# A change to a kernel

A Trainium2 kernel in Tile for eight cores. Each change is traced through the code before it is run; then its result is given, and at the end why.

## The inputs

From the reference program:

~~~python
kernel_name = 'mk_xattn_ffn_d1_seqx_r8_f92dd9'
~~~

The reference program's inputs, by name, type and shape, before any split over the cores:

~~~text
x: bfloat16 [64, 64, 128]
ctx_1024: bfloat16 [64, 64, 128]
L0_xattn_Wq: bfloat16 [128, 128]
L0_xattn_bq: bfloat16 [128]
L0_xattn_Wk: bfloat16 [128, 128]
L0_xattn_bk: bfloat16 [128]
L0_xattn_Wv: bfloat16 [128, 128]
L0_xattn_bv: bfloat16 [128]
L0_xattn_Wo: bfloat16 [128, 128]
L0_xattn_bo: bfloat16 [128]
L0_ffn_gate_w: bfloat16 [8, 128]
L0_ffn_W1: bfloat16 [8, 128, 128]
L0_ffn_b1: bfloat16 [8, 128]
L0_ffn_W2: bfloat16 [8, 128, 128]
L0_ffn_b2: bfloat16 [8, 128]
~~~

## The kernel

This version passes the check below.

~~~python
import numpy as np
from concourse import bass, mybir
from concourse.libnrt import (
    PhysicalAddress,
    get_dma_mask_from_physical,
    logical_to_physical_core_id,
)
CH = ("core_a", "core_b", "hbm")
BF = mybir.dt.bfloat16
F32 = mybir.dt.float32
I32 = mybir.dt.int32
ALU = mybir.AluOpType
ACT = mybir.ActivationFunctionType
AX = mybir.AxisListType
ENG = mybir.EngineType
CAP = 640.0
EPS = 1e-5
SC = float(1.0 / np.sqrt(np.float32(8.0)))
QMAX = 10.0
KMAX = 17.0
def input_shard_spec():
    return {"x": (CH, None, None), "ctx_1024": (CH, None, None)}
def _consts():
    p = np.arange(128)
    cols = [
        ((p % 32) // 8)[:, None] == np.arange(4)[None, :],
        (p // 8)[:, None] == np.arange(16)[None, :],
        ((p // 8)[:, None] == np.arange(16)[None, :]) * (KMAX / QMAX) ** 2,
        ((p % 32) // 2)[:, None] == np.arange(2)[None, :],
        np.eye(128) - 1.0 / 128,
        (p % 32 % 2)[:, None] == (p // 64)[None, :],
    ]
    return np.ascontiguousarray(np.concatenate([np.asarray(c, np.float32) for c in cols], axis=1))
def kernel(tc, ins, outs):
    nc = tc.nc
    table = _consts()
    ctab = nc.inline_tensor(table.astype(mybir.dt.np(BF)), name="ctab")
    with (
        tc.sbuf_pool(name="sb", bufs=1) as sb,
        tc.psum_pool(name="ps", bufs=1) as ps,
    ):
        with tc.manual_schedule(engines={ENG.PE, ENG.Activation, ENG.DVE, ENG.SP}):
            body(tc, sb, ps, ins, outs[0], ctab, table.shape[1])
def body(tc, sb, ps, ins, out, ctab, ncols):
    nc = tc.nc
    T = lambda shape, dt, name: sb.tile(shape, dt, name=name)
    S2 = lambda name: ps.tile([128, 2, 512], F32, name=name, tag="s", bufs=2)
    M = lambda shape, dt, name: ps.tile(shape, dt, name=name, tag="m", bufs=3)
    P = lambda shape, dt, name: ps.tile(shape, dt, name=name, tag="p", bufs=1)
    xt = T([128, 2, 2, 128], BF, "xt")
    ct = T([128, 2, 2, 128], BF, "ct")
    cst = T([128, ncols], BF, "cst")
    wn = T([128, 4, 128], BF, "wn")
    rows = T([128, 3, 128], BF, "rows")
    brow = T([128, 136], BF, "brow")
    gn = T([8, 128], BF, "gn")
    w1 = T([128, 8, 128], BF, "w1")
    w2 = T([128, 8, 128], BF, "w2")
    b1r = T([8, 128], BF, "b1r")
    b2r = T([8, 128], BF, "b2r")
    ones = T([128, 256], BF, "ones")
    ident = T([128, 128], BF, "ident")
    vmp = T([128, 8, 16, 9], BF, "vmp")
    thr = T([1, 9], F32, "thr")
    wgt = T([1, 9], F32, "wgt")
    mhalf = T([128, 4], F32, "mhalf")
    exw = T([128, 2], F32, "exw")
    idg = T([128, 136], BF, "idg")
    nc.vector.memset(mhalf[:], -0.5)
    nc.vector.memset(rows[:], 0.0)
    nc.gpsimd.memset(brow[:], 0.0)
    nc.vector.memset(ones[:], 1.0)
    nc.vector.memset(vmp[:], 0.0)
    for b in range(2):
        nc.vector.memset(vmp[64 * b : 64 * b + 64, :, b::2, 8:9], 1.0)
    nc.gpsimd.memset(ident[:], 0.0)
    nc.gpsimd.affine_select(
        out=ident[:], in_=ident[:], compare_op=ALU.not_equal, fill=1.0, base=0, pattern=[[-1, 128]], channel_multiplier=1
    )
    nc.gpsimd.dma_start(out=rows[0:1, 2, :], in_=ins["L0_xattn_bv"][:].unsqueeze(0))
    nc.gpsimd.dma_start(out=brow[0:1, 0:128], in_=ins["L0_xattn_bo"][:].unsqueeze(0))
    nc.gpsimd.memset(thr[:, 0:8], CAP + 0.5)
    nc.gpsimd.memset(thr[:, 8:9], 1023.5)
    nc.gpsimd.memset(wgt[:, 0:8], 1.0)
    nc.gpsimd.memset(wgt[:, 8:9], 16.0)
    tok = lambda a: a.rearrange("b s d -> (b s) d").rearrange("(u p i) d -> p u i d", p=128, i=2)
    row = lambda n: ins["L0_xattn_" + n][:].unsqueeze(0)
    nc.sync.dma_start(out=xt[:], in_=tok(ins["x"]))
    nc.scalar.dma_start(out=ct[:], in_=tok(ins["ctx_1024"]))
    nc.scalar.activation(out=exw[:, 0:1], in_=mhalf[:, 0:1], func=ACT.Exp)
    nc.sync.dma_start(out=wn[:, 1, :], in_=ins["L0_xattn_Wk"][:, :])
    nc.scalar.dma_start(out=wn[:, 0, :], in_=ins["L0_xattn_Wq"][:, :])
    nc.sync.dma_start(out=rows[0:1, 0, :], in_=row("bk"))
    nc.scalar.dma_start(out=wn[:, 2, :], in_=ins["L0_xattn_Wv"][:, :])
    nc.sync.dma_start(out=cst[:], in_=ctab[:, :])
    nc.sync.dma_start(out=rows[0:1, 1, :], in_=row("bq"))
    nc.sync.dma_start(out=wn[:, 3, :], in_=ins["L0_xattn_Wo"][:, :])
    nc.sync.dma_start(out=gn[:], in_=ins["L0_ffn_gate_w"][:, :])
    nc.sync.dma_start(out=w1[:], in_=ins["L0_ffn_W1"].rearrange("e h f -> h e f"))
    nc.sync.dma_start(out=w2[:], in_=ins["L0_ffn_W2"].rearrange("e f h -> f e h"))
    nc.sync.dma_start(out=b1r[:], in_=ins["L0_ffn_b1"][:, :])
    nc.sync.dma_start(out=b2r[:], in_=ins["L0_ffn_b2"][:, :])
    maskh = cst[:, 0:4]
    hm = [cst[:, 4:20], cst[:, 20:36]]
    maskj = cst[:, 36:38]
    cen = cst[:, 38:166]
    selh = cst[:, 166:294]
    def bmaj(t, u):
        return t[:].rearrange("d (u c i p) -> d u i c p", u=2, c=4, i=2)[:, u]
    half = lambda a: a.rearrange("d i (c p) -> d i c p", c=4)
    st = T([128, 4, 6], F32, "st")
    mv = T([128, 4, 2], F32, "mv")
    ve = T([128, 4], F32, "ve")
    rstd = T([128, 4], F32, "rstd")
    ctT = T([128, 512], BF, "ctT")
    wT = T([128, 2, 128], BF, "wT")
    wvo = T([128, 264], BF, "wvo")
    wvT, wox = wvo[:, 0:128], wvo[:, 128:264]
    kT = T([128, 512], BF, "kT")
    qT = T([128, 512], BF, "qT")
    kx = T([128, 8, 4, 64], BF, "kx")
    xn = T([128, 4, 128], BF, "xn")
    xnT = T([128, 512], BF, "xnT")
    lo, hi = slice(0, 256), slice(256, 512)
    xT = T([128, 4, 128], BF, "xT")
    bcol = T([128, 1], F32, "bcol")
    boc = T([128, 1], BF, "boc")
    gT = T([128, 8], BF, "gT")
    def stats(u):
        ts = (2 * u, 2 * u + 1)
        for t in ts:
            nc.vector.bn_stats(out=st[:, t, :], in_=xt[:, u, t % 2, :])
        for t in ts:
            nc.vector.bn_aggr(out=mv[:, t, :], in_=st[:, t, :])
        c = slice(2 * u, 2 * u + 2)
        nc.vector.tensor_scalar(out=ve[:, c], in0=mv[:, c, 1], scalar1=EPS, scalar2=None, op0=ALU.add)
        nc.gpsimd.tensor_tensor(out=rstd[:, c], in0=ve[:, c], in1=mhalf[:, c], op=ALU.pow)
    def norm(t):
        nc.vector.tensor_scalar(
            out=xn[:, t, :], in0=xt[:, t // 2, t % 2, :],
            scalar1=mv[:, t, 0:1], scalar2=rstd[:, t : t + 1], op0=ALU.subtract, op1=ALU.mult,
        )
    def maskk(u):
        for h in range(4):
            nc.vector.tensor_scalar(
                out=kx[:, 4 * u : 4 * u + 4, h, :],
                in0=kT[:, 256 * u : 256 * u + 256].rearrange("p (c k) -> p c k", c=4),
                scalar1=maskh[:, h : h + 1], scalar2=None, op0=ALU.mult,
            )
    def wtrans(k, dst):
        nc.tensor.transpose(dst, wn[:, k, :], ident[:])
    def bias(dst, k):
        nc.tensor.matmul(dst, lhsT=rows[:, k, :], rhs=ones[:], start=True, stop=False)
    def proj(dst, k, rhs):
        nc.tensor.matmul(dst, lhsT=wT[:, k, :], rhs=rhs, start=False, stop=True)
    stats(0)
    stats(1)
    bank = lambda t, n: t.bitcast(BF)[:, 0 : 128 * n].rearrange("p (t d) -> p t d", d=128)
    px = P([128, 4, 128], BF, "px")
    for t in range(4):
        nc.tensor.transpose(px[:, t, :], xt[:, t // 2, t % 2, :], ident[:])
    pc = bank(S2("s_c")[:, 0, :], 4)
    for t in range(4):
        nc.tensor.transpose(pc[:, t, :], ct[:, t // 2, t % 2, :], ident[:])
    s_w = S2("s_w")
    pwk, pwq, pwv = (bank(s_w[:, k, 128 * j : 128 * j + 128], n) for k, j, n in ((0, 0, 1), (0, 2, 1), (1, 0, 2)))
    pb = s_w[:, 1, 256:258]
    nc.tensor.transpose(pwk[:, 0, :], wn[:, 1, :], ident[:])
    nc.scalar.copy(out=bmaj(ctT, 0), in_=half(pc[:, 0:2, :]))
    nc.scalar.copy(out=wT[:, 1, :], in_=pwk[:, 0, :])
    nc.scalar.copy(out=bmaj(ctT, 1), in_=half(pc[:, 2:4, :]))
    nc.scalar.copy(out=xT[:, 0:2, :], in_=px[:, 0:2, :])
    pk = [M([128, 256], F32, f"pk{u}") for u in range(2)]
    bias(pk[0][:], 0)
    bias(pk[1][:], 0)
    norm(0)
    norm(1)
    proj(pk[0][:], 1, ctT[:, lo])
    nc.scalar.copy(out=kT[:, lo], in_=pk[0][:])
    nc.tensor.transpose(pwq[:, 0, :], wn[:, 0, :], ident[:])
    nc.vector.tensor_copy(out=wT[:, 0, :], in_=pwq[:, 0, :])
    pn = [M([128, 2, 128], BF, "pn0")]
    for t in (0, 1):
        nc.tensor.transpose(pn[0][:, t, :], xn[:, t, :], ident[:])
    proj(pk[1][:], 1, ctT[:, hi])
    nc.scalar.copy(out=bmaj(xnT, 0), in_=half(pn[0][:]))
    nc.scalar.copy(out=kT[:, hi], in_=pk[1][:])
    maskk(0)
    pq = [M([128, 256], F32, "pq0")]
    bias(pq[0][:], 1)
    proj(pq[0][:], 0, xnT[:, lo])
    nc.tensor.matmul(pb[:, 0:1], lhsT=rows[:, 2, :], rhs=ones[:, 0:1], start=True, stop=True)
    nc.tensor.matmul(pb[:, 1:2], lhsT=brow[:, 0:128], rhs=ones[:, 0:1], start=True, stop=True)
    for k in range(2):
        nc.tensor.transpose(pwv[:, k, :], wn[:, 2 + k, :], ident[:])
    nc.scalar.copy(out=wvo[:, 0:256], in_=pwv.rearrange("p t d -> p (t d)"))
    nc.scalar.copy(out=qT[:, lo], in_=pq[0][:])
    norm(2)
    norm(3)
    nc.vector.tensor_copy(out=bcol[:], in_=pb[:, 0:1])
    nc.vector.tensor_copy(out=boc[:], in_=pb[:, 1:2])
    maskk(1)
    pv = M([128, 8, 8, 8], F32, "pv")
    for p in range(2):
        for n in range(8):
            nc.tensor.matmul(
                pv[64 * p : 64 * p + 64, n], lhsT=ctT[:, 64 * n : 64 * n + 64],
                rhs=wvT.rearrange("e (j p d) -> e p j d", p=2, d=8)[:, p], start=True, stop=True,
            )
    def evac_v(p, copy):
        r = slice(64 * p, 64 * p + 64)
        copy(out=vmp[r, :, p::2, 0:8], in_=pv[r])
    evac_v(0, nc.scalar.copy)
    evac_v(1, nc.vector.tensor_copy)
    pt = [T([128, 4, 512], BF, f"pt{u}") for u in range(2)]
    def scoresT(u, tiles):
        for v in range(2):
            for b in range(2):
                for j in range(2):
                    for g, (s, k) in tiles.items():
                        r = slice(32 * g, 32 * g + 32)
                        n = 4 * u + 2 * v + b
                        o = 256 * v + 128 * b + 64 * j
                        nc.tensor.matmul(
                            s[:, k, o : o + 64],
                            lhsT=kx[r, n, 2 * j : 2 * j + 2, :].rearrange("p h k -> p (h k)"),
                            rhs=qT[r, 64 * n : 64 * n + 64], start=True, stop=True,
                        )
    def expo(dst, src):
        nc.scalar.activation(out=dst, in_=src, func=ACT.Exp, scale=SC)
    def expn(u, v, gp, s):
        c = slice(256 * v, 256 * v + 256)
        expo(pt[u][:, 2 * gp : 2 * gp + 2, c], s[:, :, c])
    def values(po, src, vm, gs):
        for g in gs:
            for j in range(2):
                for b in range(2):
                    o = 128 * b + 64 * j
                    h = 4 * g + 2 * j
                    nc.tensor.matmul(
                        po[64 * b : 64 * b + 64, h : h + 2, :].rearrange("p h d -> p (h d)"),
                        lhsT=src(g)[:, o : o + 64],
                        rhs=vm[:, b, h : h + 2, :].rearrange("p h d -> p (h d)"), start=True, stop=True,
                    )
    def scale(po, rec, on, h0, h1):
        h = slice(h0, h1)
        nc.vector.reciprocal(out=rec[:, h, :], in_=po[:, h, 8:9])
        nc.vector.tensor_tensor(
            out=on[:, h, :], in0=po[:, h, 0:8], in1=rec[:, h, :].to_broadcast([128, h1 - h0, 8]), op=ALU.mult
        )
    def transposed(on, pot):
        nc.tensor.transpose(pot, on[:].rearrange("p h d -> p (h d)"), ident[:])
    imaj = lambda a: a.rearrange("d (i b p) -> d b i p", i=2, b=2)
    bmj = lambda a: a.rearrange("d (b i p) -> d b i p", b=2, i=2)
    x1b = [T([128, 256], BF, f"x1b{u}") for u in range(2)]
    lg = T([128, 4, 8], F32, "lg")
    mx = T([128, 4, 8], F32, "mx")
    sel = T([128, 4, 8], BF, "sel")
    def residual(u, p1):
        for i in range(2):
            nc.tensor.matmul(p1[:, i, :], lhsT=xT[:, 2 * u + i, :], rhs=idg[:], start=(i == 0), stop=False)
        nc.tensor.matmul(
            p1[:], lhsT=ones[:, 0:128], rhs=brow[:].unsqueeze(1).to_broadcast([128, 2, 136]), start=False, stop=False
        )
    def project(n, p1, oT):
        r = slice(64 * (n % 2), 64 * (n % 2) + 64)
        for i in range(2):
            nc.tensor.matmul(p1[r, i, :], lhsT=oT[:, 64 * i : 64 * i + 64], rhs=wox, start=False, stop=(i == 1))
    def logits(n, p1):
        u, r = n // 2, slice(64 * (n % 2), 64 * (n % 2) + 64)
        nc.vector.tensor_copy(out=lg[r, 2 * u : 2 * u + 2, :], in_=p1[r, :, 128:136])
    def route(u):
        for i in range(2):
            nc.vector.max(out=mx[:, 2 * u + i, :], in_=lg[:, 2 * u + i, :])
        nc.vector.tensor_tensor(
            out=sel[:, 2 * u : 2 * u + 2, :], in0=lg[:, 2 * u : 2 * u + 2, :],
            in1=mx[:, 2 * u : 2 * u + 2, 1:2].to_broadcast([128, 2, 8]), op=ALU.is_ge,
        )
    cnt = T([1, 9], F32, "cnt")
    sq = [T([128, 512], BF, f"sq{k}") for k in range(2)]
    nmax = T([128, 1], F32, "nmax")
    okh = T([128, 1], BF, "okh")
    nc.gpsimd.tensor_tensor(out=sq[0][:], in0=kT[:], in1=kT[:], op=ALU.mult)
    def bound():
        pn2 = M([128, 2, 4, 16], F32, "pn2")
        for k in range(2):
            for t in range(4):
                nc.tensor.matmul(
                    pn2[:, k, t, :], lhsT=sq[k][:, 128 * t : 128 * t + 128], rhs=hm[k], start=True, stop=True
                )
        nc.vector.tensor_reduce(out=nmax[:], in_=pn2[:], axis=AX.XYZ, op=ALU.max)
        nc.vector.tensor_scalar(out=okh[:], in0=nmax[:], scalar1=KMAX * KMAX, scalar2=None, op0=ALU.is_le)
    rec = [T([128, 16, 1], F32, f"rec{n}") for n in range(4)]
    on = [T([128, 16, 8], BF, f"on{n}") for n in range(4)]
    oT = [T([128, 128], BF, f"oT{n}") for n in range(4)]
    pair = lambda n: vmp[:, 2 * n : 2 * n + 2]
    probs = lambda n: lambda g: pt[n // 2][:, g, 256 * (n % 2) : 256 * (n % 2) + 256]
    s0 = [S2("s00"), S2("s01")]
    scoresT(0, {g: (s0[g // 2], g % 2) for g in range(4)})
    nc.scalar.copy(out=xT[:, 2:4, :], in_=px[:, 2:4, :])
    pn.append(M([128, 2, 128], BF, "pn1"))
    for t in (2, 3):
        nc.tensor.transpose(pn[1][:, t - 2, :], xn[:, t, :], ident[:])
    nc.vector.tensor_copy(out=bmaj(xnT, 1), in_=half(pn[1][:]))
    pq.append(M([128, 256], F32, "pq1"))
    bias(pq[1][:], 1)
    pg = P([128, 8], BF, "pg")
    nc.tensor.transpose(pg[:], gn[:], ident[0:8, 0:8])
    nc.vector.tensor_copy(out=gT[:], in_=pg[:])
    proj(pq[1][:], 0, xnT[:, hi])
    nc.vector.tensor_copy(out=qT[:, hi], in_=pq[1][:])
    nc.gpsimd.tensor_copy(out=idg[:, 0:128], in_=ident[:])
    nc.gpsimd.tensor_tensor(out=sq[1][:], in0=qT[:], in1=qT[:], op=ALU.mult)
    acc, po = {}, {}
    def pairs(n):
        acc[n] = M([128, 512], F32, f"acc{n}")
        po[n] = acc[n][:, 0:144].rearrange("p (h d) -> p h d", d=9)
    pp = {}
    def biased(act, out, in_):
        if act:
            nc.scalar.activation(out=out, in_=in_, func=ACT.Identity, bias=bcol[:, 0:1])
        else:
            nc.vector.tensor_scalar(out=out, in0=in_, scalar1=bcol[:, 0:1], scalar2=None, op0=ALU.add)
    def head(n):
        pot = acc[n][:, 256:320].bitcast(BF)
        transposed(on[n], pot)
        biased(n == 2, imaj(oT[n][:]), bmj(pot))
    def res(u):
        pp[u] = P([128, 2, 136], F32, f"p1{u}")
        residual(u, pp[u])
    def tail(n):
        u, r = n // 2, slice(64 * (n % 2), 64 * (n % 2) + 64)
        p1 = pp[u]
        project(n, p1, oT[n])
        xo = x1b[u][r, :].rearrange("p (i d) -> p i d", i=2)
        if n == 3:
            nc.scalar.copy(out=xo[:, 0, :], in_=p1[r, 0, 0:128])
            nc.vector.tensor_copy(out=xo[:, 1, :], in_=p1[r, 1, 0:128])
        elif n == 2:
            nc.scalar.copy(out=xo, in_=p1[r, :, 0:128])
        else:
            nc.vector.tensor_copy(out=xo, in_=p1[r, :, 0:128])
        logits(n, p1)
    expn(0, 0, 0, s0[0])
    expn(0, 0, 1, s0[1])
    expn(0, 1, 0, s0[0])
    expn(0, 1, 1, s0[1])
    pairs(0)
    values(po[0], probs(0), pair(0), range(4))
    pg2 = P([128, 8], F32, "pg2")
    nc.tensor.matmul(pg2[:], lhsT=cen, rhs=gT[:], start=True, stop=True)
    nc.vector.tensor_copy(out=idg[:, 128:136], in_=pg2[:])
    s1 = [S2("s10"), S2("s11")]
    for gp in range(2):
        scoresT(1, {2 * gp + k: (s1[gp], k) for k in range(2)})
    expn(1, 0, 0, s1[0])
    expn(1, 0, 1, s1[1])
    scale(po[0], rec[0], on[0], 0, 16)
    pg3 = P([128, 16], F32, "pg3")
    nc.tensor.matmul(pg3[:, 0:8], lhsT=wn[:, 3, :], rhs=idg[:, 128:136], start=True, stop=True)
    nc.tensor.matmul(pg3[0:1, 8:16], lhsT=boc[:], rhs=idg[:, 128:136], start=True, stop=True)
    nc.vector.tensor_copy(out=wox[:, 128:136], in_=pg3[:, 0:8])
    nc.vector.tensor_copy(out=brow[0:1, 128:136], in_=pg3[0:1, 8:16])
    pairs(1)
    values(po[1], probs(1), pair(1), range(4))
    scale(po[1], rec[1], on[1], 0, 16)
    expn(1, 1, 0, s1[0])
    expn(1, 1, 1, s1[1])
    head(0)
    res(0)
    pairs(2)
    values(po[2], probs(2), pair(2), range(4))
    head(1)
    scale(po[2], rec[2], on[2], 0, 16)
    tail(0)
    pairs(3)
    values(po[3], probs(3), pair(3), range(2))
    tail(1)
    scale(po[3], rec[3], on[3], 0, 8)
    values(po[3], probs(3), pair(3), range(2, 4))
    scale(po[3], rec[3], on[3], 8, 16)
    head(2)
    res(1)
    head(3)
    tail(2)
    bound()
    tail(3)
    route(0)
    route(1)
    every = [T([128, 8, 256], BF, f"every{u}") for u in range(2)]
    allc = T([1, 8, 9], F32, "allc")
    def counts(n=""):
        pcn = P([1, 9], F32, "pcn" + n)
        nc.tensor.matmul(pcn[:, 8:9], lhsT=okh[:], rhs=ones[:, 0:1], start=True, stop=True)
        for t in range(4):
            nc.tensor.matmul(pcn[:, 0:8], lhsT=ones[:, 0:1], rhs=sel[:, t, :], start=(t == 0), stop=(t == 3))
        nc.vector.tensor_copy(out=cnt[:], in_=pcn[:])
    counts()
    ov = out.rearrange("b s d -> (b s) d").rearrange("(r u p i) d -> u p r (i d)", r=8, u=2, i=2)
    with tc.collective(
        replica_groups=[list(range(8))], shared_outs=[every[0][:], every[1][:], allc[:]], sems=5
    ) as cc:
        for arm in tc.SwitchCoreId([ENG.Pool, ENG.SP], n=512):
            r = arm.logical % 8
            phys = lambda k: logical_to_physical_core_id(arm.logical - r + k, arm.node_id_4)
            tgt = PhysicalAddress.from_phys(phys(0), node_id=arm.node_id_4)
            mask = get_dma_mask_from_physical(int(arm) % 128, phys(0))
            sl = lambda n: slice(64 * (n % 2), 64 * (n % 2) + 64)
            if r != 0:
                for n in range(4):
                    cc.remote_dma(
                        every[n // 2][sl(n), r, :], x1b[n // 2][sl(n), :], remote_sem=cc.sems[n],
                        pid=tgt.pnc, routing_id=tgt.rid, dma_engine_mask=mask,
                    )
            if r == 0:
                tot = sum(bin(get_dma_mask_from_physical(phys(k), phys(0))).count("1") for k in range(1, 8))
                for n in range(4):
                    nc.sync.dma_start(out=ov[n // 2, sl(n), 0], in_=x1b[n // 2][sl(n), :])
                    cc.wait_inc(cc.sems[n], tot, acquire=[every[n // 2][sl(n)]])
                    nc.sync.dma_start(out=ov[n // 2, sl(n), 1:8], in_=every[n // 2][sl(n), 1:8])
        inc = cc.remote_dma_broadcast_einops(allc[:], cnt[:], remote_sem=cc.sems[4], repeat="R p e -> S p R e")
        cc.wait_inc(cc.sems[4], inc, acquire=[allc[:]])
    tot9 = T([1, 9], F32, "tot9")
    code = T([1, 1], I32, "code")
    def total(src):
        nc.vector.tensor_reduce(out=tot9[:], in_=src.rearrange("p r e -> p e r"), axis=AX.X, op=ALU.add)
    total(allc[:])
    flag = T([1, 9], F32, "flag")
    nc.vector.tensor_tensor(out=flag[:], in0=tot9[:], in1=thr[:], op=ALU.is_lt)
    nc.vector.tensor_tensor(out=flag[:], in0=flag[:], in1=wgt[:], op=ALU.mult)
    with nc.allow_low_precision(reason="small integers"):
        nc.vector.tensor_reduce(out=code[:], in_=flag[:], axis=AX.X, op=ALU.add)
    need = nc.values_load(
        code[:], min_val=0, max_val=24, skip_runtime_bounds_check_because="a sum of eight flags and one flag of 16"
    )
    def guarded():
        qc = T([128, 128], BF, "g_q")
        kc = T([128, 2, 4, 64], BF, "g_k")
        vc = T([128, 2, 16, 9], BF, "g_v")
        mexp = T([128, 4, 32], BF, "g_mexp")
        mx2 = T([128, 2, 128], BF, "g_mx2")
        ptc = T([128, 4, 256], BF, "g_pt")
        grec = T([128, 16, 1], F32, "g_rec")
        gon = T([128, 16, 8], BF, "g_on")
        goT = T([128, 4, 128], BF, "g_oT")
        nc.vector.memset(mexp[:], 0.0)
        with tc.For_i(0, 4, 1) as n:
            nc.vector.tensor_copy(out=qc[:], in_=qT[:, bass.ds(n * 128, 128)])
            nc.vector.tensor_copy(out=kc[:], in_=kx[:, bass.ds(n * 2, 2)])
            nc.vector.tensor_copy(out=vc[:], in_=vmp[:, bass.ds(n * 2, 2)])
            for g in range(4):
                r = slice(32 * g, 32 * g + 32)
                s = M([128, 4, 64], F32, f"g_s{g}")
                for b in range(2):
                    nc.tensor.matmul(
                        s[64 * b : 64 * b + 64], lhsT=qc[r, 64 * b : 64 * b + 64], rhs=kc[r, b], start=True, stop=True
                    )
                nc.vector.tensor_reduce(out=mexp[:, g, 0:4], in_=s[:], axis=AX.X, op=ALU.max, negate=True)
            pm = M([128, 128], BF, "g_pm")
            nc.tensor.transpose(pm[:], mexp[:].rearrange("p g h -> p (g h)"), ident[:])
            for j in range(2):
                nc.vector.tensor_scalar(out=mx2[:, j, :], in0=pm[:], scalar1=maskj[:, j : j + 1], scalar2=None, op0=ALU.mult)
            po = P([128, 16, 9], F32, "g_po")
            for g in range(4):
                r = slice(32 * g, 32 * g + 32)
                s = M([128, 256], F32, f"g_st{g}")
                nc.tensor.matmul(
                    s[:], lhsT=selh[r, :], rhs=mx2[r].rearrange("p j (b q) -> p b j q", b=2), start=True, stop=False
                )
                for b in range(2):
                    for j in range(2):
                        o = 128 * b + 64 * j
                        nc.tensor.matmul(
                            s[:, o : o + 64], lhsT=kc[r, b, 2 * j : 2 * j + 2, :].rearrange("p h k -> p (h k)"),
                            rhs=qc[r, 64 * b : 64 * b + 64], start=False, stop=(b == 1 and j == 1),
                        )
                expo(ptc[:, g, :], s[:])
            values(po, lambda g: ptc[:, g, :], vc[:], range(4))
            scale(po, grec, gon, 0, 16)
            pt_ = M([128, 128], BF, "g_pot")
            transposed(gon, pt_[:])
            biased(False, goT[:, bass.ds(n, 1), :].rearrange("d n (i b p) -> d (n b) i p", i=2, b=2), bmj(pt_[:]))
        for u in range(2):
            p = P([128, 2, 136], F32, f"g_p1{u}")
            residual(u, p)
            for n in (2 * u, 2 * u + 1):
                project(n, p, goT[:, n, :])
            nc.vector.tensor_copy(out=x1b[u][:].rearrange("p (i d) -> p i d", i=2), in_=p[:, :, 0:128])
            for n in (2 * u, 2 * u + 1):
                logits(n, p)
        route(0)
        route(1)
        counts("g")
        again = T([1, 8, 9], F32, "g_allc")
        with tc.collective(replica_groups=[list(range(8))], shared_outs=[again[:]], sems=1) as cc:
            inc = cc.remote_dma_broadcast_einops(again[:], cnt[:], remote_sem=cc.sems[0], repeat="R p e -> S p R e")
            cc.wait_inc(cc.sems[0], inc, acquire=[again[:]])
        total(again[:])
    with tc.If(need > 0):
        with tc.If(need > 15):
            guarded()
        ffn(tc, T, M, P, S2, x1b, lg, mx, sel, tot9[:, 0:8], ident, ones, w1, w2, b1r, b2r, out)
def ffn(tc, T, M, P, S2, x1b, lg, mx, sel, tot8, ident, ones, w1, w2, b1r, b2r, out):
    nc = tc.nc
    tile = lambda t: x1b[t // 2][:, 128 * (t % 2) : 128 * (t % 2) + 128]
    st = T([128, 4, 6], F32, "f_st")
    mv = T([128, 4, 2], F32, "f_mv")
    for t in range(4):
        nc.vector.bn_stats(out=st[:, t, :], in_=tile(t))
    for t in range(4):
        nc.vector.bn_aggr(out=mv[:, t, :], in_=st[:, t, :])
    ve = T([128, 4], F32, "f_ve")
    nc.vector.tensor_scalar(out=ve[:], in0=mv[:, :, 1], scalar1=EPS, scalar2=None, op0=ALU.add)
    rstd = T([128, 4], F32, "f_rstd")
    nc.scalar.activation(out=ve[:], in_=ve[:], func=ACT.Ln)
    nc.scalar.activation(out=rstd[:], in_=ve[:], func=ACT.Exp, scale=-0.5)
    xn = T([128, 4, 128], BF, "f_xn")
    for t in range(4):
        nc.vector.tensor_scalar(
            out=xn[:, t, :], in0=tile(t), scalar1=mv[:, t, 0:1], scalar2=rstd[:, t : t + 1],
            op0=ALU.subtract, op1=ALU.mult,
        )
    pn = M([128, 4, 128], BF, "f_pn")
    for t in range(4):
        nc.tensor.transpose(pn[:, t, :], xn[:, t, :], ident[:])
    xnT = T([128, 4, 128], BF, "f_xnT")
    nc.scalar.copy(out=xnT[:], in_=pn[:])
    pb = M([128, 8], BF, "f_pb")
    nc.tensor.transpose(pb[:], b1r[:], ident[0:8, 0:8])
    b1c = T([128, 8], F32, "f_b1c")
    nc.vector.tensor_copy(out=b1c[:], in_=pb[:])
    sh = T([128, 4, 8], F32, "f_sh")
    nc.vector.tensor_tensor(out=sh[:], in0=lg[:], in1=mx[:, :, 0:1].to_broadcast([128, 4, 8]), op=ALU.subtract)
    nc.vector.tensor_tensor(out=sh[:], in0=sh[:], in1=rstd[:].unsqueeze(2).to_broadcast([128, 4, 8]), op=ALU.mult)
    ex = T([128, 4, 8], F32, "f_ex")
    nc.scalar.activation(out=ex[:], in_=sh[:], func=ACT.Exp)
    sm = T([128, 4, 1], F32, "f_sm")
    nc.vector.tensor_reduce(out=sm[:], in_=ex[:], axis=AX.X, op=ALU.add)
    nc.vector.reciprocal(out=sm[:], in_=sm[:])
    nc.vector.tensor_tensor(out=ex[:], in0=ex[:], in1=sm[:].to_broadcast([128, 4, 8]), op=ALU.mult)
    nc.vector.tensor_tensor(out=ex[:], in0=ex[:], in1=sel[:], op=ALU.mult)
    keep = T([1, 8], BF, "f_keep")
    nc.vector.tensor_scalar(out=keep[:], in0=tot8, scalar1=CAP, scalar2=None, op0=ALU.is_le)
    pkp = M([128, 8], F32, "f_pkp")
    nc.tensor.matmul(pkp[:], lhsT=ones[0:1, 0:128], rhs=keep[:], start=True, stop=True)
    keepb = T([128, 1, 8], F32, "f_keepb")
    nc.vector.tensor_copy(out=keepb[:, 0, :], in_=pkp[:])
    comb = T([128, 4, 8], BF, "f_comb")
    nc.vector.tensor_tensor(out=comb[:], in0=ex[:], in1=keepb[:].to_broadcast([128, 4, 8]), op=ALU.mult)
    pct = M([8, 4, 128], BF, "f_pct")
    for t in range(4):
        nc.tensor.transpose(pct[:, t, :], comb[:, t, :], ident[:])
    cT = T([8, 4, 128], BF, "f_cT")
    nc.vector.tensor_copy(out=cT[:], in_=pct[:])
    pick = T([8, 8, 128], BF, "f_pick")
    nc.vector.tensor_copy(out=pick[:], in_=ident[0:8, 0:8].unsqueeze(2).to_broadcast([8, 8, 128]))
    hs = T([128, 8, 512], BF, "f_hs")
    for e in range(8):
        z = S2(f"f_z{e}")[:, 0, :]
        nc.tensor.matmul(z, lhsT=w1[:, e, :], rhs=xnT[:].rearrange("d t p -> d (t p)"), start=True, stop=True)
        h = T([128, 512], BF, f"f_h{e}")
        nc.scalar.activation(out=h[:], in_=z, func=ACT.Relu, bias=b1c[:, e : e + 1])
        cb = S2(f"f_cb{e}")[:, 0, :]
        nc.tensor.matmul(cb, lhsT=pick[:, e, :], rhs=cT[:].rearrange("e t p -> e (t p)"), start=True, stop=True)
        nc.vector.tensor_tensor(out=hs[:, e, :], in0=cb, in1=h[:], op=ALU.mult)
    py = S2("f_py")[:, 0, :]
    nc.tensor.matmul(py, lhsT=b2r[:], rhs=cT[:].rearrange("e t p -> e (t p)"), start=True, stop=False)
    for e in range(8):
        nc.tensor.matmul(py, lhsT=w2[:, e, :], rhs=hs[:, e, :], start=False, stop=(e == 7))
    yT = T([128, 512], BF, "f_yT")
    nc.scalar.copy(out=yT[:], in_=py)
    pyt = M([128, 4, 128], BF, "f_pyt")
    for t in range(4):
        nc.tensor.transpose(pyt[:, t, :], yT[:, 128 * t : 128 * t + 128], ident[:])
    res = T([128, 512], BF, "f_res")
    for u in range(2):
        nc.vector.tensor_tensor(
            out=res[:, 256 * u : 256 * u + 256], in0=pyt[:, 2 * u : 2 * u + 2, :].rearrange("p t d -> p (t d)"),
            in1=x1b[u][:], op=ALU.add,
        )
    full = T([128, 8, 512], BF, "f_full")
    with tc.collective(replica_groups=[list(range(8))], shared_outs=[full[:]], sems=1) as cc:
        inc = cc.remote_dma_broadcast_einops(full[:], res[:], remote_sem=cc.sems[0], repeat="R p f -> S p R f")
        cc.wait_inc(cc.sems[0], inc, acquire=[full[:]])
    for u in range(2):
        nc.sync.dma_start(
            out=out.rearrange("b s d -> (b s) d").rearrange("(r u p i) d -> u p r (i d)", r=8, u=2, i=2)[u],
            in_=full[:, :, 256 * u : 256 * u + 256],
        )
~~~

## The check

Each version is built for the chip and then run in the instruction-level simulator with its race detector on. The run must end, and the outputs must be finite and agree with the reference within bounds. A version can fail by a data race, a semaphore race, a deadlock, NaN or inf, wrong values, a read of memory that it has not written, or a refusal by the build. The simulator fills memory that was never written with NaN and refuses most reads of bytes that still belong to an earlier tile. Tile gives a tile its slot at its first write; tiles of one tag take their slots in the order in which the code first writes them, while other ready work may be reordered; a deadlock over slots is found when the kernel is built. The race detector takes semaphore waits and drains, with what follows from them, as order. Queue order serves between TensorE's matmuls and transposes, except in the row-tile case below; on another engine it does not order a compute instruction's write after an earlier compute instruction's read, whatever the distance. It also counts as data races, when nothing orders them, two engines on one PSUM bank and 32-partition quadrant, reads included; two matmuls from different row tiles of one tiling mode into one bank and quadrant; and two Pool instructions in which different Q7 cores both read or both write the same 16 partitions, the cores being counted from each operand's start partition. A wait on an engine's compute instruction covers its earlier compute instructions. Most reads of SBUF or PSUM bytes last written under another tensor's name are refused, padding included.

## Change 1, to the kernel above

~~~diff
--- before.py
+++ after.py
@@ -185,33 +185,20 @@
     proj(pk[1][:], 1, ctT[:, hi])
     nc.scalar.copy(out=bmaj(xnT, 0), in_=half(pn[0][:]))
     nc.scalar.copy(out=kT[:, hi], in_=pk[1][:])
+    nc.scalar.copy(out=xT[:, 2:4, :], in_=px[:, 2:4, :])
     maskk(0)
     pq = [M([128, 256], F32, "pq0")]
     bias(pq[0][:], 1)
     proj(pq[0][:], 0, xnT[:, lo])
+    nc.scalar.copy(out=qT[:, lo], in_=pq[0][:])
     nc.tensor.matmul(pb[:, 0:1], lhsT=rows[:, 2, :], rhs=ones[:, 0:1], start=True, stop=True)
     nc.tensor.matmul(pb[:, 1:2], lhsT=brow[:, 0:128], rhs=ones[:, 0:1], start=True, stop=True)
     for k in range(2):
         nc.tensor.transpose(pwv[:, k, :], wn[:, 2 + k, :], ident[:])
     nc.scalar.copy(out=wvo[:, 0:256], in_=pwv.rearrange("p t d -> p (t d)"))
-    nc.scalar.copy(out=qT[:, lo], in_=pq[0][:])
     norm(2)
     norm(3)
-    nc.vector.tensor_copy(out=bcol[:], in_=pb[:, 0:1])
-    nc.vector.tensor_copy(out=boc[:], in_=pb[:, 1:2])
     maskk(1)
-    pv = M([128, 8, 8, 8], F32, "pv")
-    for p in range(2):
-        for n in range(8):
-            nc.tensor.matmul(
-                pv[64 * p : 64 * p + 64, n], lhsT=ctT[:, 64 * n : 64 * n + 64],
-                rhs=wvT.rearrange("e (j p d) -> e p j d", p=2, d=8)[:, p], start=True, stop=True,
-            )
-    def evac_v(p, copy):
-        r = slice(64 * p, 64 * p + 64)
-        copy(out=vmp[r, :, p::2, 0:8], in_=pv[r])
-    evac_v(0, nc.scalar.copy)
-    evac_v(1, nc.vector.tensor_copy)
     pt = [T([128, 4, 512], BF, f"pt{u}") for u in range(2)]
     def scoresT(u, tiles):
         for v in range(2):
@@ -260,7 +247,7 @@
         for i in range(2):
             nc.tensor.matmul(p1[:, i, :], lhsT=xT[:, 2 * u + i, :], rhs=idg[:], start=(i == 0), stop=False)
         nc.tensor.matmul(
-            p1[:], lhsT=ones[:, 0:128], rhs=brow[:].unsqueeze(1).to_broadcast([128, 2, 136]), start=False, stop=False
+            p1, lhsT=ones[:, 0:128], rhs=brow[:].unsqueeze(1).to_broadcast([128, 2, 136]), start=False, stop=False
         )
     def project(n, p1, oT):
         r = slice(64 * (n % 2), 64 * (n % 2) + 64)
@@ -297,20 +284,41 @@
     probs = lambda n: lambda g: pt[n // 2][:, g, 256 * (n % 2) : 256 * (n % 2) + 256]
     s0 = [S2("s00"), S2("s01")]
     scoresT(0, {g: (s0[g // 2], g % 2) for g in range(4)})
-    nc.scalar.copy(out=xT[:, 2:4, :], in_=px[:, 2:4, :])
     pn.append(M([128, 2, 128], BF, "pn1"))
     for t in (2, 3):
         nc.tensor.transpose(pn[1][:, t - 2, :], xn[:, t, :], ident[:])
     nc.vector.tensor_copy(out=bmaj(xnT, 1), in_=half(pn[1][:]))
+    nc.vector.tensor_copy(out=bcol[:], in_=pb[:, 0:1])
+    nc.vector.tensor_copy(out=boc[:], in_=pb[:, 1:2])
     pq.append(M([128, 256], F32, "pq1"))
     bias(pq[1][:], 1)
     pg = P([128, 8], BF, "pg")
     nc.tensor.transpose(pg[:], gn[:], ident[0:8, 0:8])
     nc.vector.tensor_copy(out=gT[:], in_=pg[:])
     proj(pq[1][:], 0, xnT[:, hi])
+    pg2 = P([128, 8], F32, "pg2")
+    nc.tensor.matmul(pg2[:], lhsT=cen, rhs=gT[:], start=True, stop=True)
+    nc.vector.tensor_copy(out=idg[:, 128:136], in_=pg2[:])
     nc.vector.tensor_copy(out=qT[:, hi], in_=pq[1][:])
     nc.gpsimd.tensor_copy(out=idg[:, 0:128], in_=ident[:])
     nc.gpsimd.tensor_tensor(out=sq[1][:], in0=qT[:], in1=qT[:], op=ALU.mult)
+    pv = M([128, 8, 8, 8], F32, "pv")
+    for p in range(2):
+        for n in range(8):
+            nc.tensor.matmul(
+                pv[64 * p : 64 * p + 64, n], lhsT=ctT[:, 64 * n : 64 * n + 64],
+                rhs=wvT.rearrange("e (j p d) -> e p j d", p=2, d=8)[:, p], start=True, stop=True,
+            )
+    def evac_v(p, copy):
+        r = slice(64 * p, 64 * p + 64)
+        copy(out=vmp[r, :, p::2, 0:8], in_=pv[r])
+    pg3 = P([128, 16], F32, "pg3")
+    nc.tensor.matmul(pg3[:, 0:8], lhsT=wn[:, 3, :], rhs=idg[:, 128:136], start=True, stop=True)
+    nc.tensor.matmul(pg3[0:1, 8:16], lhsT=boc[:], rhs=idg[:, 128:136], start=True, stop=True)
+    nc.vector.tensor_copy(out=wox[:, 128:136], in_=pg3[:, 0:8])
+    nc.vector.tensor_copy(out=brow[0:1, 128:136], in_=pg3[0:1, 8:16])
+    evac_v(0, nc.vector.tensor_copy)
+    evac_v(1, nc.vector.tensor_copy)
     acc, po = {}, {}
     def pairs(n):
         acc[n] = M([128, 512], F32, f"acc{n}")
@@ -321,13 +329,11 @@
             nc.scalar.activation(out=out, in_=in_, func=ACT.Identity, bias=bcol[:, 0:1])
         else:
             nc.vector.tensor_scalar(out=out, in0=in_, scalar1=bcol[:, 0:1], scalar2=None, op0=ALU.add)
+    pots = {}
     def head(n):
-        pot = acc[n][:, 256:320].bitcast(BF)
+        pot = pots[n % 2]
         transposed(on[n], pot)
-        biased(n == 2, imaj(oT[n][:]), bmj(pot))
-    def res(u):
-        pp[u] = P([128, 2, 136], F32, f"p1{u}")
-        residual(u, pp[u])
+        biased(n < 3, imaj(oT[n][:]), bmj(pot))
     def tail(n):
         u, r = n // 2, slice(64 * (n % 2), 64 * (n % 2) + 64)
         p1 = pp[u]
@@ -336,57 +342,45 @@
         if n == 3:
             nc.scalar.copy(out=xo[:, 0, :], in_=p1[r, 0, 0:128])
             nc.vector.tensor_copy(out=xo[:, 1, :], in_=p1[r, 1, 0:128])
-        elif n == 2:
+        else:
             nc.scalar.copy(out=xo, in_=p1[r, :, 0:128])
-        else:
-            nc.vector.tensor_copy(out=xo, in_=p1[r, :, 0:128])
-        logits(n, p1)
     expn(0, 0, 0, s0[0])
     expn(0, 0, 1, s0[1])
     expn(0, 1, 0, s0[0])
     expn(0, 1, 1, s0[1])
-    pairs(0)
-    values(po[0], probs(0), pair(0), range(4))
-    pg2 = P([128, 8], F32, "pg2")
-    nc.tensor.matmul(pg2[:], lhsT=cen, rhs=gT[:], start=True, stop=True)
-    nc.vector.tensor_copy(out=idg[:, 128:136], in_=pg2[:])
     s1 = [S2("s10"), S2("s11")]
     for gp in range(2):
         scoresT(1, {2 * gp + k: (s1[gp], k) for k in range(2)})
-    expn(1, 0, 0, s1[0])
-    expn(1, 0, 1, s1[1])
-    scale(po[0], rec[0], on[0], 0, 16)
-    pg3 = P([128, 16], F32, "pg3")
-    nc.tensor.matmul(pg3[:, 0:8], lhsT=wn[:, 3, :], rhs=idg[:, 128:136], start=True, stop=True)
-    nc.tensor.matmul(pg3[0:1, 8:16], lhsT=boc[:], rhs=idg[:, 128:136], start=True, stop=True)
-    nc.vector.tensor_copy(out=wox[:, 128:136], in_=pg3[:, 0:8])
-    nc.vector.tensor_copy(out=brow[0:1, 128:136], in_=pg3[0:1, 8:16])
-    pairs(1)
-    values(po[1], probs(1), pair(1), range(4))
-    scale(po[1], rec[1], on[1], 0, 16)
-    expn(1, 1, 0, s1[0])
-    expn(1, 1, 1, s1[1])
+    for v in range(2):
+        for gp in range(2):
+            expn(1, v, gp, s1[gp])
+    pp[0] = P([128, 2, 136], F32, "p10")
+    residual(0, pp[0][:])
+    def av(n):
+        pairs(n)
+        values(po[n], probs(n), pair(n), range(4))
+        scale(po[n], rec[n], on[n], 0, 16)
+    av(0)
+    av(1)
+    av(2)
+    pots[0] = S2("potA")[:, 0, 0:64].bitcast(BF)
     head(0)
-    res(0)
-    pairs(2)
-    values(po[2], probs(2), pair(2), range(4))
+    av(3)
+    pots[1] = M([128, 128], BF, "potB")[:]
     head(1)
-    scale(po[2], rec[2], on[2], 0, 16)
     tail(0)
-    pairs(3)
-    values(po[3], probs(3), pair(3), range(2))
+    head(2)
+    pp[1] = S2("p11")[:, 0, 0:272].rearrange("p (i d) -> p i d", i=2)
+    residual(1, pp[1])
     tail(1)
-    scale(po[3], rec[3], on[3], 0, 8)
-    values(po[3], probs(3), pair(3), range(2, 4))
-    scale(po[3], rec[3], on[3], 8, 16)
-    head(2)
-    res(1)
     head(3)
     tail(2)
     bound()
     tail(3)
-    route(0)
-    route(1)
+    for n in range(4):
+        logits(n, pp[n // 2])
+        if n % 2 == 1:
+            route(n // 2)
     every = [T([128, 8, 256], BF, f"every{u}") for u in range(2)]
     allc = T([1, 8, 9], F32, "allc")
     def counts(n=""):
@@ -482,7 +476,7 @@
             biased(False, goT[:, bass.ds(n, 1), :].rearrange("d n (i b p) -> d (n b) i p", i=2, b=2), bmj(pt_[:]))
         for u in range(2):
             p = P([128, 2, 136], F32, f"g_p1{u}")
-            residual(u, p)
+            residual(u, p[:])
             for n in (2 * u, 2 * u + 1):
                 project(n, p, goT[:, n, :])
             nc.vector.tensor_copy(out=x1b[u][:].rearrange("p (i d) -> p i d", i=2), in_=p[:, :, 0:128])
~~~

### Trace

1. The hunks, in the diff's order.
 - The ACT copy into `xT[:, 2:4, :]` from `px` (tag p) moves up, ahead of `maskk(0)`.
 - The ACT copy into `qT[:, lo]` moves ahead of the `pb` matmuls.
 - The DVE copies of `bcol` and `boc` out of `pb`, and the whole `pv` block (tag m), leave the place before `scoresT`.
 - `residual` now takes an AP `p1`. The guarded caller passes `p[:]`.
 - The `bcol` and `boc` copies reappear after the DVE copy `bmaj(xnT, 1)`. `pg2` and `pg3` (tag p) move up, `pv` follows `sq[1]`, and both `evac_v` calls go to DVE.
 - `head` uses `pots` (`potA` in tag s, `potB` in tag m). `res` is gone; `p10` stays in tag p and `p11` goes to tag s. `biased` takes ACT for n < 3.
 - `scores`, `expn`, `values` and `scale` are regrouped by `av`, and the logits move to the end with `route`.

2. The moved copy out of `px`. The four transposes into `px` precede it on TensorE, and `norm` reads `xt`, not `xT`. The next tile of tag p is `pg`, which must wait for `px`'s last reader. That reader, `nc.scalar.copy(out=xT[:, 2:4, :], in_=px[:, 2:4, :])`, now follows the copy of `kT[:, hi]`, which needs only `proj(pk[1][:], ...)`. It closes.

3. The `qT[:, lo]` copy reads `pq[0]` after `proj(pq[0][:], 0, xnT[:, lo])` and needs nothing later. Its bank is in tag m, away from `s_w`. It closes.

4. The moved `pb` reads. Question: who still holds the bank in which `pb` lies? The lines are `s_w = S2("s_w")` and `pb = s_w[:, 1, 256:258]`. So `pb` is part of the tile `s_w`, and its readers `nc.vector.tensor_copy(out=bcol[:], in_=pb[:, 0:1])` and `nc.vector.tensor_copy(out=boc[:], in_=pb[:, 1:2])` count among `s_w`'s accessors. The slot of `s_w` is free only after both.

5. Slots of tag s: `bufs=2`, each of two banks. First writes in code order are, ahead of `ffn`, `s_c` (slot 0), `s_w` (slot 1), `s00`, `s01`, `s10`, `s11`, `potA`, `p11`. `s_c` is free after the two `ctT` copies on ACT, so `s00` can take slot 0. `s01` then needs the other slot, because `s00` is live until `expn(0, 1, 0, s0[0])`, which also needs later score matmuls. Slot 1 belongs to `s_w`.

6. The loop of `scoresT(0, ...)` by hand. Trip v=0, b=0, j=0 runs g = 0, 1, 2, 3 over tiles `(s0[g // 2], g % 2)`. g=0 writes `s00` bank 0, g=1 writes `s00` bank 1, and g=2 writes `s01` bank 0, columns 0 to 63. So the third of its 32 matmuls is the first write of `s01`. A middle trip (v=1, b=0, j=0) and the last (v=1, b=1, j=1, offset 448) all stand behind that third matmul on TensorE.

7. The DVE side. After `maskk(1)` the DVE code order is `tensor_copy(out=bmaj(xnT, 1), in_=half(pn[1][:]))`, then `bcol`, then `boc`. The first of these reads `pn1`, written by `nc.tensor.transpose(pn[1][:, t - 2, :], xn[:, t, :], ident[:])` for t = 2, 3. Those transposes come after `scoresT(0, ...)` in the TensorE code.

8. Question: can any engine step over its waiting instruction? The body runs under `tc.manual_schedule(engines={ENG.PE, ENG.Activation, ENG.DVE, ENG.SP})`, which names both TensorE and DVE, so their order is the code's order. The Trainium skill's PSUM page gives a strict FIFO for VectorE and program order for matmuls, with only weight loads pulled ahead; neither queue lets the later instruction run first.

9. The chain is then closed. Matmul three of `scoresT(0)` waits for `s_w`'s release. The release waits for `bcol` and `boc` on DVE. Those stand behind the `bmaj(xnT, 1)` copy. That copy waits for the `pn1` transposes, which stand behind matmul three. In the version before, both `pb` copies preceded `maskk(1)` and needed nothing coded behind the scores, so no such cycle existed. Here it does not depend on timing.

10. Tag m, briefly: `pk0`, `pk1`, `pn0` fill three slots; `pq0`, `pn1`, `pq1`, `pv`, `acc0` follow as copies free them. `acc3` needs `acc0`, released by `scale(po[0], ...)`. `potB` needs `acc1`, released likewise. `head` no longer uses `acc`, so no later reader holds one. No cycle there.

11. Tag p, ahead of the guarded part: `px`, `pg`, `pg2`, `pg3`, `p10`, `pcn`. Each one's readers are coded before the next one's first write. `residual(0, ...)` reads `idg` and `brow` columns 128 to 135 after the `pg2` and `pg3` copies. `pg3` reads `boc`, written earlier in DVE order.

12. Late tag s: `potA` takes `s10`'s place after its exponentials and `p11` takes `s11`'s. `head(2)` rewrites `potA` after the ACT `biased` of `head(0)`; both are Tile dependencies. `p11` is an AP of 272 fp32 in one bank, and `start=(i == 0)` clears that bank once before the accumulation. The ACT copies and DVE logits on one bank are serialized by tracked dependencies. `bitcast(BF)` of 64 fp32 columns gives 128 bf16 columns, as the transpose needs.

13. Operands: `evac_v` on DVE reads PSUM and writes SBUF, which is legal, and `vmp`'s ones column was set before. `biased` on ACT with a per-partition `bcol` bias is legal.

14. Weighing: the only fault found is the cycle of step 9, certain under the code order of the four engines, and met at the build when slots are given out. The remaining doubt is whether the schedule would let DVE take the ready `bcol` copy early; the `manual_schedule` line speaks against it. The forecast is a deadlock over the slot of `s_w`.

Verdict before the run: it deadlocks (chance of passing: 10 in 100).

### Result

The version deadlocked.

~~~text
concourse.bass_interp.DeadlockException: Deadlock detected!
Tile s01_259 (needed by I-262, InstMatmult from kernel.py::211) is waiting for a slot of tag 's' of pool 'ps' (bufs=2); all of that tag's slots are held by s00_258, s_w_191.
If the tiles on a line above must be live at the same time, raise bufs= for their tag or give some of them another tag.
Core 0, ins I-263, InstMatmult from kernel.py::211 deadlocked waiting for instruction I-262, InstMatmult from kernel.py::211 to start in instruction I-263
Core 0, ins I-264, InstMatmult from kernel.py::211 deadlocked waiting for instruction I-263, InstMatmult from kernel.py::211 to start in instruction I-264
Core 0, ins I-268, InstMatmult from kernel.py::211 deadlocked waiting for instruction I-265, InstMatmult from kernels/tile_own_8
~~~

## Trying a fix

Step 9 found it: I-262 is the third score matmul, the first write of `s01_259`; `s00_258` and `s_w_191` hold both slots. The repair puts both `pb` reads ahead of the DVE copy that needs the `pn1` transposes. The message's last line is cut.

~~~diff
--- before.py
+++ after.py
@@ -288,7 +288,7 @@
     for t in (2, 3):
         nc.tensor.transpose(pn[1][:, t - 2, :], xn[:, t, :], ident[:])
-    nc.vector.tensor_copy(out=bmaj(xnT, 1), in_=half(pn[1][:]))
     nc.vector.tensor_copy(out=bcol[:], in_=pb[:, 0:1])
     nc.vector.tensor_copy(out=boc[:], in_=pb[:, 1:2])
+    nc.vector.tensor_copy(out=bmaj(xnT, 1), in_=half(pn[1][:]))
     pq.append(M([128, 256], F32, "pq1"))
     bias(pq[1][:], 1)
~~~

After `maskk(1)` both copies need nothing coded behind the scores, so `s_w` is released and `s01` gets its slot. No tile, bank or byte is added. The risk is a fault that the build had not yet reached, in the regrouped `av`, `potA`, `potB` and `p11` part. Recounting slots of tags s, m and p finds no further cycle there. Chance of passing: 86 in 100.

The patched version passed the check.

The pass confirms that with the two `pb` copies ahead of the `bmaj(xnT, 1)` copy the build finds no cycle over slots, and the outputs hold; the patched version was not run on a chip. The patch cures the fault. It gives up only the place of the `bcol` and `boc` copies behind the `bmaj(xnT, 1)` copy; they still stand after `maskk(1)`. By the code, any place for them after the two `pb` matmuls and ahead of the `bmaj(xnT, 1)` copy would also serve.

## Why change 1 failed

A view holds its tile's slot: `pb = s_w[:, 1, 256:258]` keeps the tag "s" slot of `s_w` until `bcol` and `boc` have been copied, and an engine named in `manual_schedule` keeps its code order. Both rules rest on the code, and the message bears out the holders. Before the change, both copies stood ahead of `maskk(1)` on DVE and of the `bmaj(xnT, 1)` copy.

On a chip. The build stops while the instructions are being ordered, so no program exists and nothing reaches a chip.

The trace in hindsight. The forecast was right. Steps 4 to 9 decided it, and they hold. The message confirms the waiting tile and both holders. The doubt in step 14, whether DVE might take the `bcol` copy early, is settled: the order held.

Step 1 has a false detail: `av` groups only `pairs`, `values` and `scale`, while the `scoresT` and `expn` calls stay outside it. The verdict does not rest on this. Steps 2, 3, 10, 11, 12 and 13 concern places that the patched version shares, and it passed the check.

To carry over. When a change moves the last read of a view such as `pb` later on an in-order engine, find the pool tile it belongs to and check that no instruction now ahead of that read depends on a later tile of the same tag that needs this tile's slot, either directly or through another engine's code order.
